# A change to a kernel

A Trainium2 kernel in Tile. Each change is traced through the code before it is run; then its result is given, and at the end why.

## The inputs

From the reference program:

~~~python
kernel_name = 'mk_adj_resnorm_d2_adj_1024_1dfe27'
def setup_inputs(seed: int = 0):
    np.random.seed(seed)
    _w = jnp.asarray
    def _rec_inputs():
        import jax
        import jax.numpy as jnp
        _gk = jax.random.key(seed)
        x = 7.22e-05 + 1 * jax.random.normal(jax.random.fold_in(_gk, 1), (2708, 1024), jnp.float32)
        _a = jax.random.bernoulli(jax.random.fold_in(_gk, 2), 0.00295421, (2708, 2708))
        _a = jnp.logical_or(_a, jnp.swapaxes(_a, -1, -2))
        _a = jnp.logical_or(_a, jnp.eye(2708, dtype=bool))
        adj = _a.astype(jnp.int32)
        return x, adj
    x, adj = _rec_inputs()
    def _L0_gnn_setup():
        import jax, jax.numpy as jnp
        import numpy as np
        N, D, O = (8192, 1024, 1024)
        key = jax.random.key(seed)
        ks = jax.random.split(key, 6)
        s = 1.0 / np.sqrt(D)
        x = jax.random.normal(ks[0], (N, D), dtype=jnp.float32)
        adj = jax.random.randint(ks[1], (N, N), 0, 2, dtype=jnp.int32)
        Wf = jax.random.normal(ks[2], (D, D), dtype=jnp.float32) * s
        Wg = jax.random.normal(ks[3], (D, D), dtype=jnp.float32) * s
        W = jax.random.normal(ks[4], (D, O), dtype=jnp.float32) * s
        bf = jnp.zeros((D,), dtype=jnp.float32)
        bg = jnp.zeros((D,), dtype=jnp.float32)
        bW = jnp.zeros((O,), dtype=jnp.float32)
        return {'x': x, 'adj': adj, 'Wf': Wf, 'bf': bf, 'Wg': Wg, 'bg': bg, 'W': W, 'bW': bW}
    _L0_gnn_all = _L0_gnn_setup()
    _L0_gnn_in = {k: v for k, v in _L0_gnn_all.items() if k in ('Wf', 'bf', 'Wg', 'bg', 'W', 'bW', )}
    del _L0_gnn_all
    def _L1_gnn_setup():
        import jax, jax.numpy as jnp
        import numpy as np
        N = 8192
        F_IN = 1024
        F_OUT = 1024
        ALPHA = 0.2
        NEG_INF = -9000000000000000.0
        key = jax.random.key(seed)
        k0, k1, k2, k3, k4 = jax.random.split(key, 5)
        input = jax.random.normal(k0, (N, F_IN), dtype=jnp.float32)
        W = jax.random.normal(k1, (F_IN, F_OUT), dtype=jnp.float32) * np.sqrt(2.0 / (F_IN + F_OUT)).astype(np.float32)
        a1 = jax.random.normal(k2, (F_OUT, 1), dtype=jnp.float32) * 0.05
        a2 = jax.random.normal(k3, (F_OUT, 1), dtype=jnp.float32) * 0.05
        adj = jax.random.randint(k4, (N, N), 0, 2, dtype=jnp.int32)
        return {'input': input, 'adj': adj, 'W': W, 'a1': a1, 'a2': a2}
    _L1_gnn_all = _L1_gnn_setup()
    _L1_gnn_in = {k: v for k, v in _L1_gnn_all.items() if k in ('W', 'a1', 'a2', )}
    del _L1_gnn_all
    return {
        "x": x,
        "adj": adj,
        "L0_gnn_Wf": _L0_gnn_in["Wf"],
        "L0_gnn_bf": _L0_gnn_in["bf"],
        "L0_gnn_Wg": _L0_gnn_in["Wg"],
        "L0_gnn_bg": _L0_gnn_in["bg"],
        "L0_gnn_W": _L0_gnn_in["W"],
        "L0_gnn_bW": _L0_gnn_in["bW"],
        "L1_gnn_W": _L1_gnn_in["W"],
        "L1_gnn_a1": _L1_gnn_in["a1"],
        "L1_gnn_a2": _L1_gnn_in["a2"],
    }
~~~

## The kernel

This version passes the check below. Parts that the changes do not touch are left out, as marked.

~~~python
from contextlib import ExitStack
import concourse.bass as bass
import concourse.tile as tile
from concourse import mybir
from concourse.masks import make_identity
from concourse._compat import with_exitstack
F32 = mybir.dt.float32
BF16 = mybir.dt.bfloat16
I32 = mybir.dt.int32
AF = mybir.ActivationFunctionType
ALU = mybir.AluOpType
AX = mybir.AxisListType
# ... lines 13 to 43 left out
class InOrder:
    def __init__(self, tc, engine):
        self.tc, self.engine, self.last = tc, engine, None
    def __getattr__(self, name):
        op = getattr(self.engine, name)
        def run(*args, **kwargs):
            made = self.tc.keep_in_program_order(op(*args, **kwargs))
            if self.last is not None:
# ... lines 52 to 80 left out
def listed_path(ctx, tc, x, adj, Wf, bf, Wg, bg, W, bW, W1, a1, a2, out):
    nc = tc.nc
    P = 128
    N, D = x.shape
    KC = D // P
    H = D // 512
    TW = D + 4
    NB = (N + P - 1) // P
    nsize = [min(P, N - P * b) for b in range(NB)]
    NG = (N + 31) // 32
    nrows = [32] + [P] * (NB - 1)
# ... lines 92 to 95 left out
    Q = 4
    assert len(TILES) == NG == 4 * NB - 3 and max(TILES) <= QT
    R0, R1 = 20, 33
    covers = lambda r: next(g for g in range(1, NG + 1, 4) if sum(TILES[:g]) >= r)
    NSL0 = covers(R1)
    pe, dve, act, pool, sp = (InOrder(tc, e) for e in (nc.tensor, nc.vector, nc.scalar, nc.gpsimd, nc.sync))
    const = ctx.enter_context(tc.tile_pool(name="const", bufs=1))
    small = ctx.enter_context(tc.tile_pool(name="small", bufs=3))
    dram = ctx.enter_context(tc.tile_pool(name="dram", bufs=1, space=bass.MemoryType.DRAM))
    ps_t = ctx.enter_context(tc.tile_pool(name="ps_t", bufs=2, space=bass.MemoryType.PSUM))
    ps_m = ctx.enter_context(tc.tile_pool(name="ps_m", bufs=2, space=bass.MemoryType.PSUM))
    ps_s = ctx.enter_context(tc.tile_pool(name="ps_s", bufs=1, space=bass.MemoryType.PSUM))
# ... lines 108 to 110 left out
    ident = const.tile([P, P], F32, name="ident")
    make_identity(nc, ident)
# ... lines 113 to 117 left out
    rep = const.tile([P, Q, 32], F32, name="rep")
    quad = const.tile([P, Q], F32, name="quad")
    nc.gpsimd.memset(quad, 0.0)
    for q in range(Q):
        rows = slice(32 * q, 32 * q + 32)
        nc.gpsimd.tensor_copy(stack[rows], ident[rows, rows])
        nc.gpsimd.memset(quad[rows, q:q + 1], 1.0)
    for q in range(Q):
        nc.gpsimd.tensor_copy(rep[:, q, :], stack)
    rep = rep.rearrange("p q i -> p (q i)")
# ... lines 128 to 142 left out
    def gather(engine, dst, table, idx, rows=N):
        return engine.indirect_dma_start(
            out=dst, out_offset=None, in_=table,
            in_offset=bass.IndirectOffsetOnAxis(ap=idx, axis=0), bounds_check=rows - 1, oob_is_err=False)
    wm = ctx.enter_context(tc.tile_pool(name="wm", bufs=1))
    M = wm.tile([P, KC, D], F32, name="M")
    rb = wm.tile([P, D], F32, name="rb")
    u1b = wm.tile([P, D], F32, name="u1b")
    u2b = wm.tile([P, D], F32, name="u2b")
    NSEG, SEG = 20, 136
    NCL = QT + 1
    with tc.tile_pool(name="pre", bufs=1) as pre:
# ... lines 155 to 191 left out
        def fill_highs():
# ... lines 193 to 195 left out
            for n, a, b in BLOCKS:
                for k, (g0, g1) in ((0, a), (2, b)):
# ... lines 198 to 200 left out
                    else:
                        for i, g in enumerate((g0, g1)):
                            nc.gpsimd.memset(h[:, at:at + 1, k + i:k + i + 1], float(g))
                at += n
        with tc.tile_pool(name="adjp", bufs=3) as adjp, tc.tile_pool(name="cands", bufs=2) as cands, \
                tc.tile_pool(name="wt", bufs=1) as wt, tc.tile_pool(name="stage", bufs=3) as stage:
            def row_parts(rest, dst):
                for i in range(3):
                    t = pre.tile([1, 512], BF16, name="part", bufs=2)
                    nc.gpsimd.tensor_copy(t, rest)
                    nc.gpsimd.dma_start(dst[i:i + 1], t)
# ... lines 212 to 222 left out
            def load_weights(upto):
                while len(loaded) < min(upto, len(order)):
                    w, k = order[len(loaded)]
                    t = stage.tile([P, D], F32, name="rows")
                    act.dma_start(t, w[k * P:(k + 1) * P, :])
                    loaded.append(t)
            at = iter(range(len(order)))
            def turned(dst):
                n = next(at)
                load_weights(n + 3)
                t = loaded[n]
                for k0 in range(0, KC, 4):
                    pt = ps_t.tile([P, 4, P], F32, name="pt")
                    for i in range(4):
                        pe.transpose(pt[:, i, :], t[:, (k0 + i) * P:(k0 + i + 1) * P], ident)
                    act.copy(dst[:, k0:k0 + 4, :], pt)
            def weights():
# ... lines 240 to 243 left out
                def m_product(k, h):
                    pm = ps_m.tile([P, H, 512], F32, name="pm")
# ... lines 246 to 248 left out
                    late.append(lambda: act.copy(M[:, k, h * 512:(h + 1) * 512], pm[:, 0, :]))
                def c_product(h):
                    half = slice(h * 512, (h + 1) * 512)
                    pm = ps_m.tile([P, H, 512], F32, name="pm")
# ... lines 253 to 257 left out
                    def take():
                        crow = pre.tile([1, 512], F32, name="rest", bufs=3)
                        act.copy(crow, pm[0:1, 0, :])
                        act.copy(rb[64:128, half], pm[64:128, 0, :])
                        for q in range(2):
                            act.copy(rb[32 * q:32 * q + 32, half], pm[64 + 32 * q:96 + 32 * q, 0, :])
                        row_parts(crow, c3[:, half])
                    late.append(take)
                def u_product(h, wT):
                    half = slice(h * 512, (h + 1) * 512)
                    pm = ps_m.tile([P, H, 512], F32, name="pm")
# ... lines 269 to 272 left out
                    def take():
                        for j, u in enumerate((u1b, u2b)):
                            mine, other = 64 * j, 64 - 64 * j
                            act.copy(u[mine:mine + 64, half], pm[mine:mine + 64, 0, :])
                            for q in (0, 32):
                                act.copy(u[other + q:other + q + 32, half], pm[mine + q:mine + q + 32, 0, :])
                    late.append(take)
                four = pre.tile([32, P], F32, name="four")
                for i, v in enumerate((bg, bf, a1, a2)):
# ... lines 282 to 287 left out
                pt = ps_t.tile([P, 4, P], F32, name="pt")
                pe.transpose(pt[:, 0, :32], four, ident[:32, :32])
                act.copy(cols.rearrange("p v k -> p (v k)"), pt[:, 0, :32])
                yield
                WgT[1] = half_tile()
                for k in range(KC):
# ... lines 294 to 298 left out
                    if k in (2, 5):
                        half = slice(k // 3 * 512, k // 3 * 512 + 512)
# ... lines 301 to 303 left out
                    yield
# ... lines 305 to 309 left out
                pt = ps_t.tile([P, 4, P], F32, name="pt")
                pe.matmul(pt[:, 0, 0:1], ones.to_broadcast([P, P]), t1, start=True, stop=True)
                act.copy(s0, pt[:, 0, 0:1])
                yield
                W1T = None
                for k in range(KC):
# ... lines 316 to 320 left out
                    yield
                flush()
                c_product(1)
                yield
# ... lines 325 to 329 left out
                yield
                flush()
                u_product(1, W1T)
                yield
                flush()
            def lists(b):
# ... lines 336 to 340 left out
                for cut in ([slice(0, 10 * SEG), slice(10 * SEG, N)] if b == 0 else [slice(0, N)]):
# ... lines 342 to 357 left out
            def keep_lists(b):
                n = nsize[b]
                act.activation(PL[:n, b], L[:n, b].rearrange("p (t q) -> p q t", q=Q), AF.Relu,
                                     scale=-1.0, bias=none[:n])
                act.dma_start(LD.rearrange("(n q) t -> n (q t)", q=Q)[b * P:b * P + n, :],
                                    PL[:n, b].rearrange("p q t -> p (q t)"))
            steps = weights()
            for b in range(NB):
# ... lines 366 to 370 left out
                if b > 0:
                    next(steps, None)
            for b in range(NB - 3, NB):
                keep_lists(b)
            for _ in steps:
# ... lines 376 to 385 left out
        pt = ps_t.tile([P, 4, P], F32, name="pt")
        pe.matmul(pt[:, 0, :NCL], lower, sumb[:, 0, :], start=True, stop=False)
        pe.matmul(pt[:, 0, :NCL], onesb, sumb[:, 1, :], start=False, stop=True)
        same = pre.tile([P, NB, NB], F32, name="same")
        nc.vector.tensor_tensor(same, bc(cls, 2, [P, NB, NB]), bc(cls, 1, [P, NB, NB]), op=ALU.is_equal)
# ... lines 391 to 405 left out
        act.activation(low4[:, :, 0, :], low, AF.Copy, scale=part4)
# ... lines 407 to 412 left out
        pt = ps_t.tile([P, 4, P], F32, name="pt")
# ... lines 414 to 419 left out
        pt = ps_t.tile([P, 4, P], F32, name="pt")
        pe.matmul(pt[:, 0, :NG], rep[:64], at64, start=True, stop=True)
        nc.vector.tensor_scalar(ids[:32, 0:1], pt[:32, 0, 0:1], 0.25, None, op0=ALU.mult)
        nc.vector.tensor_scalar(idq, pt[:, 0, :NG], qcol, None, op0=ALU.add)
        for q in range(Q):
            rows = slice(32 * q, 32 * q + 32)
            nc.vector.tensor_scalar(ids[rows, 1:], pt[rows, 0, 1:NG].rearrange("p (b g) -> p g b", g=Q)[:, q, :],
# ... lines 427 to 434 left out
    def turn(rows, n, dst, halves=False):
        pts = []
        for k0 in range(0, KC, 4):
            pt = ps_t.tile([P, 4, P], F32, name="pt")
            at = slice(64, 64 + n) if halves and k0 and n < P else slice(0, n)
            for k in range(4):
                pe.transpose(pt[:, k, :n], rows[at, (k0 + k) * P:(k0 + k + 1) * P], ident[at, at])
            pts.append(pt)
        yield
        for k0, pt in zip(range(0, KC, 4), pts):
            if halves and k0 and n == P:
                for a, b in ((0, 64), (64, 0)):
                    act.copy(dst[:, k0:k0 + 4, a:a + 64], pt[:, :, b:b + 64])
            else:
                act.copy(dst[:, k0:k0 + 4, :n], pt[:, :, :n])
    def product(n, xT, w, row=None):
        pm = ps_m.tile([P, H, 512], F32, name="pm")
        for h in range(H):
            half_product(pm, h, n, xT, w, row)
        return pm
    def half_product(pm, h, n, xT, w, row=None):
        c = slice(h * 512, (h + 1) * 512)
        if row is not None:
            pe.matmul(pm[:n, h, :], ones3[row:row + 3, :n], rows3[row:row + 3, c], start=True, stop=False)
        for k in range(KC):
            pe.matmul(pm[:n, h, :], xT[:, k, :n], w[:, k, c],
                      start=(row is None and k == 0), stop=(k == KC - 1))
    def two_products(n, xT, w, row=None):
        halves = [ps_m.tile([P, H, 512], F32, name="pm") for h in range(H)]
        for h in range(H):
            half_product(halves[h], h, n, xT, w, row)
        return halves
    def split_product(xT, w, parts, row=None, pm=None):
        pm = ps_m.tile([P, H, 512], F32, name="pm") if pm is None else pm
        for h in range(H):
            c = slice(h * 512, (h + 1) * 512)
            if row is not None:
                pe.matmul(pm[:32, h, :], ones3[row:row + 3, :32], rows3[row:row + 3, c], start=True, stop=False)
            for k in range(KC // Q):
                for p in range(Q):
                    i = p * KC // Q + k
                    pe.matmul(pm[32 * p:32 * p + 32, h, :], xT[:, i, :32], w[:, i, c],
                              start=(k == 0 and (row is None or p > 0)), stop=(k + 1 == KC // Q))
        yield
        act.copy(parts, flat(pm))
        yield
        pm = ps_m.tile([P, H, 512], F32, name="pm")
        for h in range(H):
            pe.matmul(pm[:, h, :], rep, parts[:, h * 512:(h + 1) * 512], start=True, stop=True)
        return pm
    def whole(steps):
        while True:
            try:
                next(steps)
# ... lines 489 to 495 left out
    def norm(z, n, made=None):
        st = small.tile([P, H, 6], F32, name="bst")
        mv = small.tile([P, 2], F32, name="mv")
        for h in range(H):
            if made is not None:
                made(h)
            dve.bn_stats(st[:n, h, :], z[:n, h * 512:(h + 1) * 512])
        dve.bn_aggr(mv[:n], st[:n])
        var, r, t = (small.tile([P, 1], F32, name=s) for s in ("var", "rstd", "newton"))
        dve.tensor_scalar(var[:n], mv[:n, 1:2], EPS, None, op0=ALU.add)
        ri, ti = r.bitcast(I32), t.bitcast(I32)
        dve.tensor_scalar(ti[:n], var.bitcast(I32)[:n], 1, None, op0=ALU.logical_shift_right)
        dve.tensor_scalar(ri[:n], ti[:n], -1.0, float(0x5F3759DF), op0=ALU.mult, op1=ALU.add)
        for _ in range(3):
# ... lines 510 to 512 left out
        sh = small.tile([P, 1], F32, name="sh")
        dve.tensor_scalar(sh[:n], mv[:n, 0:1], r[:n], -1.0, op0=ALU.mult, op1=ALU.mult)
        yield
        act.activation(z[:n, :D], z[:n, :D], AF.Identity, bias=sh[:n], scale=r[:n])
    MOST = max(sum(TILES[g] for g in gs) for gs in groups)
    HALF = max(sum(TILES[g] for g in gs[k:k + 2]) for gs in groups for k in (0, 2))
    class Unit:
        pass
    def cut(most, turns, order):
        units, at = [], 0
        for i, b in enumerate(order):
            u = Unit()
            u.b, u.gs, u.at = b, groups[b], at
            u.G, u.T, u.n = len(u.gs), max(TILES[g] for g in u.gs), nrows[b]
            u.tiles = [(k, g, t) for k, g in enumerate(u.gs) for t in range(TILES[g])]
            u.col = {(k, t): m for m, (k, g, t) in enumerate(u.tiles)}
            u.tiles.sort(key=lambda m: (m[0] // turns, m[2]))
            u.sc = scores[i % 2][:, :u.G, :u.T]
            assert len(u.tiles) <= min(most, MOST)
            at += len(u.tiles)
            units.append(u)
        return units
    class Layer:
        def __init__(self, units, rings, width, table, stp, flight=None):
            self.flight, self.issued = flight, []
            self.units, self.table, self.width, self.stp = units, table, width, stp
            self.first = {g: i for i, g in enumerate(g for u in units for g in u.gs)}
            self.slots = [(t, i) for t in rings for i in range(t.shape[1])]
            self.count = len(self.slots)
            self.order = [(u, g, t) for u in units for _, g, t in u.tiles]
            assert all(self.first[g] < NSL0 for _, g, _ in self.order[:self.count])
            self.next, self.free, self.most = 0, set(), len(self.order)
        def rows(self, m):
            t, k = self.slots[m % self.count]
            return t[:, k, :self.width]
        def gathers(self):
            while self.next < min(self.most, len(self.order)) and (self.next < self.count or self.next - self.count in self.free):
                u, g, t = self.order[self.next]
                idx = SL[:, g, t:t + 1] if self.next >= self.count else SL0[:, self.first[g], t:t + 1]
                made = gather(pool, self.rows(self.next), self.table, idx)
                if self.flight is not None:
# ... lines 554 to 558 left out
                    self.issued.append(made.ins.name)
                self.next += 1
        def soft(self, u):
            sc, shape = u.sc, [P, u.G, u.T]
            mq = small.tile([P, Q], F32, name="mq")
            dve.tensor_reduce(mq[:, :u.G], sc, AX.X, ALU.max)
            m4 = small.tile([32, Q, Q], F32, name="m4")
            for q in range(Q):
                dve.tensor_copy(m4[:, :u.G, q], mq[32 * q:32 * q + 32, :u.G])
            m1 = small.tile([32, Q], F32, name="m1")
            dve.tensor_reduce(m1[:, :u.G], m4[:, :u.G, :], AX.X, ALU.max)
            for q in range(Q):
                dve.tensor_copy(mq[32 * q:32 * q + 32, :u.G], m1[:, :u.G])
            dve.tensor_tensor(sc, sc, mq[:, :u.G].unsqueeze(2).to_broadcast(shape), op=ALU.subtract)
            act.activation(sc, sc, AF.Exp)
            u.st = self.stp.tile([P, MOST, 32], F32, name="st")
            k = 0
            while k < u.G:
                n, t = 1, TILES[u.gs[k]]
                while k + n < u.G and TILES[u.gs[k + n]] == t:
                    n += 1
                c, some = u.col[k, 0], [P, n, t, 32]
                dve.tensor_tensor(u.st[:, c:c + n * t, :].rearrange("p (g t) i -> p g t i", g=n),
# ... lines 582 to 584 left out
            u.rs = small.tile([P, Q], F32, name="rs")
            dve.tensor_reduce(u.rs[:, :u.G], sc, AX.X, ALU.add)
        def sums(self, u, po, hooks, y):
            pt = ps_t.tile([P, 4, P], F32, name="pt")
            place = lambda k, h: 32 * ((k + 2 * h) % 4)
            for h in range(H):
                for k in range(u.G):
                    j = place(k, h)
                    pe.matmul(pt[j:j + 32, 0, h:h + 1], stack, u.rs[:, k:k + 1], start=True, stop=True)
            ri = small.tile([P, H], F32, name="ri")
            spans = [(slice(0, P), slice(0, H))] if u.G == 4 else \
                [(slice(j, j + 32), slice(h, h + 1)) for h in range(H) for j in (place(0, h),)]
            for rows, h in spans:
                dve.reciprocal(ri[rows, h], pt[rows, 0, h])
            index = {(k, t): m for m, (k, g, t) in enumerate(u.tiles)}
            queues = []
            for c in range(4):
                two = [(k, h) for h, k in enumerate((c, (c + 2) % 4)) if k < u.G]
                queues.append([(k, h, t) for t in range(u.T) for k, h in two if t < TILES[u.gs[k]]])
            done, halves = 0, {}
            while any(queues):
                now = [q.pop(0) for q in queues if q]
                for k, h, t in now:
                    j = place(k, h)
                    pe.matmul(po[j:j + 32, h, :], u.st[:, u.col[k, t], :],
                              self.rows(u.at + index[k, t])[:, h * 512:(h + 1) * 512],
                              start=(t == 0), stop=(t == TILES[u.gs[k]] - 1))
                for k, h, t in now:
                    halves[k, t] = halves.get((k, t), 0) + 1
                    if halves[k, t] == H:
                        self.free.add(u.at + index[k, t])
                        self.gathers()
                        for f in hooks.get(done, []):
                            f()
                        done += 1
            for k, fs in sorted(hooks.items()):
                if k >= done:
                    for f in fs:
                        f()
            for h in range(H):
                rows = slice(0, P) if u.G == 4 else slice(place(0, h), place(0, h) + 32)
                c = slice(h * 512, (h + 1) * 512)
                act.activation(y[rows, c], po[rows, h, :], AF.Copy, scale=ri[rows, h:h + 1])
    def masked(u, ks=None):
        k, n = (0, u.G) if ks is None else (ks[0], len(ks))
# ... lines 630 to 636 stand in the diff
            sc, shape = u.sc[:, k0:k0 + n, :], [P, n, u.T]
            def across(src, op):
                r4 = small.tile([32, Q, Q], F32, name="r4")
                for q in range(Q):
                    dve.tensor_copy(r4[:, :n, q], src[32 * q:32 * q + 32, :n])
                r1 = small.tile([32, Q], F32, name="r1")
                dve.tensor_reduce(r1[:, :n], r4[:, :n, :], AX.X, op)
                return r1
            mq = small.tile([P, Q], F32, name="mq")
            dve.tensor_reduce(mq[:, :n], sc, AX.X, ALU.max)
            m1 = across(mq, ALU.max)
            for q in range(Q):
                dve.tensor_copy(mq[32 * q:32 * q + 32, :n], m1[:, :n])
            dve.tensor_tensor(sc, sc, mq[:, :n].unsqueeze(2).to_broadcast(shape), op=ALU.subtract)
            act.activation(sc, sc, AF.Exp)
            u.st[k0] = self.stp.tile([P, HALF, 32], F32, name="st")
            at = 0
            for k in ks:
                t = TILES[u.gs[k]]
                some = [P, t, 32]
                dve.tensor_tensor(u.st[k0][:, at:at + t, :], sc[:, k - k0, :t].unsqueeze(2).to_broadcast(some),
                                  stack.unsqueeze(1).to_broadcast(some), op=ALU.mult)
                at += t
            rs = small.tile([P, Q], F32, name="rs")
# ... lines 661 to 671 stand in the diff
                col[k] = at
                at += TILES[u.gs[k]]
            index = {(k, t): m for m, (k, g, t) in enumerate(u.tiles)}
            for t in range(max(TILES[u.gs[k]] for k in ks)):
                for k in ks:
                    n = TILES[u.gs[k]]
# ... lines 678 to 692 stand in the diff
    def spread(v, n, name):
        qd = small.tile([P, Q], F32, name=name)
        dve.tensor_scalar(qd[:n], quad[:n], v, None, op0=ALU.mult)
        return qd
    ring = ctx.enter_context(tc.tile_pool(name="ring", bufs=1)).tile([P, R0, TW], F32, name="ring")
    with ExitStack() as s0s:
        new_pool = lambda name, bufs: s0s.enter_context(tc.tile_pool(name=name, bufs=bufs))
        Wt = new_pool("w0", 1).tile([P, KC, D], F32, name="Wt")
        tp, frp = new_pool("tp", 2), new_pool("frp", Q)
        stp, xp, yp, jp = (new_pool(n, 1) for n in ("stp0", "xp", "yp", "jp0"))
        zs = new_pool("zp", 1).tile([P, TW], F32, name="z")
        seq = [1, 0, *range(2, NB)]
        units = cut(R0, 2, seq)
        lay = Layer(units, [ring], D, x, stp)
        xb, q, qd, F, Fr, xTs, yTs, Wp, y, Z = ({} for _ in range(10))
        def load_x(b):
            xb[b] = xp.tile([P, D], F32, name="xb") if b > 0 else zs[:, :D]
            gather(pool, xb[b][:nrows[b]], x, ids[:nrows[b], b:b + 1])
        def dot(a, v, n, col):
            j = jp.tile([P, D], BF16, name="j")
            dve.scalar_tensor_tensor(j[:n], a, 1.0, v[:n], op0=ALU.mult, op1=ALU.mult, accum_out=col)
        def q_dot(b):
            n = nrows[b]
            qs = small.tile([P, 1], F32, name="qs")
            dot(xb[b][:n], rb, n, qs[:n])
            qd[b] = spread(qs[:n], n, "qd")
        def q_spread(b):
            n = nrows[b]
            pt = ps_t.tile([P, 4, P], F32, name="pt")
            pe.matmul(pt[:, 0, :Q], rep[:n], qd.pop(b)[:n], start=True, stop=True)
            yield
            q[b] = small.tile([P, Q], F32, name="q")
            dve.tensor_scalar(q[b], pt[:, 0, :Q], s0, None, op0=ALU.add)
        def x_turn(b):
            xTs[b] = tp.tile([P, KC, P], F32, name="xT")
            for _ in turn(xb[b], nrows[b], xTs[b]):
                pass
        def f_product(b):
            F[b] = product(nrows[b], xTs.pop(b), M, 0)
        def replicate(b, k):
            Fr[b, k] = frp.tile([P, D], F32, name="Fr")
            for p in range(Q):
                act.copy(Fr[b, k][32 * p:32 * p + 32, :], flat(F[b])[32 * k:32 * k + 32, :])
        def dots(u, lo, hi):
            for m in range(lo, hi):
                k, g, t = u.tiles[m]
                dot(lay.rows(u.at + m), Fr[u.b, k], P, u.sc[:, k, t:t + 1])
        def soft(u):
            dve.tensor_tensor(u.sc, u.sc, q[u.b][:, :u.G].unsqueeze(2).to_broadcast([P, u.G, u.T]), op=ALU.add)
            dve.scalar_tensor_tensor(u.sc, u.sc, 0.0, masked(u), op0=ALU.max, op1=ALU.add)
            lay.soft(u)
        def load_residual(b):
            t, at = lay.slots[(lay.next + b + 2 - NB) % lay.count]
            Z[b] = zs if b + 2 < NB else t[:, at, :]
            gather(pool, Z[b][:nrows[b], :D], x, ids[:nrows[b], b:b + 1])
        def close(b):
            n, m, z = nrows[b], valid[b], Z.pop(b)
            pm = Wp.pop(b)
            def add(h):
                c = slice(h * 512, (h + 1) * 512)
# ... lines 753 to 755 left out
            steps = norm(z, n, None if b + 1 < NB else add)
            next(steps)
            yield
            for _ in steps:
                pass
            sp.dma_start(X1S[start[b]:start[b] + m, :], z[:m, :D])
            yield
            dot(z[:n, :D], u2b, n, z[:n, D:D + 1])
            dot(z[:n, :D], u1b, n, f1[:n, b:b + 1])
            yield
            if z is not zs:
                pool.memset(z[:, D + 1:], 0.0)
            scatter(T1[:, :], ids[:m, b:b + 1], z[:m])
        def first_gathers(g0, g1):
            at = lay.first[g0]
            dve.tensor_scalar(SL0[:, at:at + g1 - g0], SL[:, g0:g1, :], float(N - 1), None, op0=ALU.min)
            lay.gathers()
# ... lines 773 to 778 left out
        lay.most = len(units[0].tiles) // 2
# ... lines 780 to 782 left out
        next(spread1)
        load_x(2)
        lay.most = len(units[0].tiles)
        lay.gathers()
        load_lists(2)
        lay.most += len(units[1].tiles)
        first_gathers(0, 1)
        x_turn(0)
        halves = two_products(P, xTs.pop(1), M, 0)
        pool.memset(zs[:, D:], 0.0)
        load_lists(3)
        next(spread0)
        for steps in (spread1, spread0):
            for _ in steps:
                pass
        xTs[2] = tp.tile([P, KC, P], F32, name="xT")
        turn2 = turn(xb[2], nrows[2], xTs[2])
        next(turn2)
        small_f = split_product(xTs.pop(0), M, yp.tile([P, D], F32, name="y"), 0,
                                ps_s.tile([P, H, 512], F32, name="po"))
        next(small_f)
        for k in range(Q):
            Fr[1, k] = frp.tile([P, D], F32, name="Fr")
        for ks in ((0, 1), (2, 3)):
            for h in range(H):
                c = slice(h * 512, (h + 1) * 512)
                for k in ks:
                    for p in range(Q):
                        act.copy(Fr[1, k][32 * p:32 * p + 32, c], halves[h][32 * k:32 * k + 32, h, :])
            for _ in turn2:
                pass
        next(small_f)
# ... lines 815 to 819 left out
        next(spread2)
        Fr[0, 0] = zs[:, :D]
        act.copy(Fr[0, 0], flat(whole(small_f)))
        act.dma_start(Wt, W.rearrange("(k p) d -> p k d", p=P))
        dots(units[0], 0, len(units[0].tiles))
        lay.most = len(lay.order)
        for g in range(5, max(g for _, g, _ in lay.order[:lay.count]) + 1, 4):
            first_gathers(g, g + 4)
        soft(units[0])
        for _ in spread2:
            pass
        closing, loaded = iter(()), 3
        for k, u in enumerate(units):
# ... lines 833 to 837 left out
            po = ps_s.tile([P, H, 512], F32, name="po")
            y[b] = yp.tile([P, D], F32, name="y")
            if back is not None:
                for _ in yTs[back][1]:
                    pass
            reps = list(range(len(nxt.gs))) if nxt is not None and not first else []
            for r in reps[:1]:
                replicate(nxt.b, r)
            next(closing, None)
            if loaded is not None:
                q_dot(loaded)
                loaded = None
            next(closing, None)
            for r in reps[1:3]:
                replicate(nxt.b, r)
            if nxt is None:
                for _ in closing:
                    pass
                Wp[back] = product(P, yTs.pop(back)[0], Wt, 32)
            lay.sums(u, po, {12: [lambda s=closing: [None for _ in s]]}, y[b])
            closing = iter(())
            if ahead is not None and not first:
# ... lines 860 to 863 left out
            if back is not None and nxt is not None:
# ... lines 865 to 871 left out
            spreading = iter(())
            if ahead is not None and not first:
                spreading = q_spread(ahead)
                next(spreading)
            for r in reps[3:]:
                replicate(nxt.b, r)
            if ahead is not None and not first:
                f_product(ahead)
            if ahead == NB - 1:
                sp.dma_start(M, W1.rearrange("(k p) d -> p k d", p=P))
            yT = tp.tile([P, KC, P], F32, name="xT")
            steps = turn(y[b], nrows[b], yT, halves=True)
            next(steps)
            yTs[b] = yT, steps
            if k + 2 == NB:
                for _ in steps:
                    pass
            if k + 4 < NB and not first:
                load_lists(seq[k + 4])
            if nxt is not None:
                dots(nxt, 0, len(nxt.tiles))
            for _ in spreading:
                pass
            if nxt is not None:
                soft(nxt)
            if back is not None:
                closing = close(back)
                next(closing)
        b = NB - 1
        load_residual(b)
        for _ in yTs[b][1]:
            pass
        Wp[b] = two_products(P, yTs.pop(b)[0], Wt, 32)
        for _ in closing:
            pass
        for _ in close(b):
# ... lines 908 to 914 stand in the diff
        order1 = sorted(range(NB), key=lambda b: (sum(TILES[g] for g in groups[b]), b))
        units = cut(R1, 2, order1)
        for u in units:
            u.st, u.ri = {}, {}
        lay = Halves(units, [ring, more], TW, T1[:, :], stp, 5)
        done1 = {b: i for i, b in enumerate(order1)}
        for u in units:
# ... lines 922 to 933 stand in the diff
            for k in ks:
                at = [lay.slots[(u.at + m) % lay.count] for m, tile in enumerate(u.tiles) if tile[0] == k]
                t0 = 0
                while t0 < len(at):
                    t, s = at[t0]
                    step = at[t0 + 1][1] - s if t0 + 1 < len(at) and at[t0 + 1][0] is t else 0
                    c = 1
                    while step > 0 and t0 + c < len(at) and at[t0 + c][0] is t and at[t0 + c][1] == s + c * step:
                        c += 1
                    dve.tensor_scalar(u.sc[:, k, t0:t0 + c], t[:, s:s + (c - 1) * step + 1:max(step, 1), D],
                                      f1q[:, u.b, k:k + 1], None, op0=ALU.add)
                    t0 += c
            sc = u.sc[:, ks[0]:ks[0] + len(ks), :]
            dve.scalar_tensor_tensor(sc, sc, SLOPE, sc, op0=ALU.mult, op1=ALU.max)
            dve.tensor_add(sc, sc, off)
            lay.soft(u, ks)
        def close1(b, pm):
            m, z = valid[b], x1[done1[b] % 3]
            sp.dma_start(z[:m], X1S[start[b]:start[b] + m, :])
            last = b == order1[-1]
            def add(h):
                c = slice(h * 512, (h + 1) * 512)
                dve.scalar_tensor_tensor(z[:m, c], pm[h][:m, h, :], 0.0, z[:m, c], op0=ALU.max, op1=ALU.add)
            if not last:
                dve.scalar_tensor_tensor(z[:m], flat(pm)[:m], 0.0, z[:m], op0=ALU.max, op1=ALU.add)
            for _ in norm(z, m, add if last else None):
                pass
            yield
            scatter(out, ids[:m, b:b + 1], z[:m])
        over = ovp.tile([P, NG, QT], F32, name="over")
        def mark_over(b):
            for g in groups[b]:
                if g == 0:
                    for q in range(Q):
                        pool.memset(over[32 * q:32 * q + valid[0], 0, TILES[0]:], 1.0)
                elif TILES[g] < QT:
                    pool.memset(over[:, g, TILES[g]:], 1.0)
        def count_over():
            dve.scalar_tensor_tensor(over, SL, float(N), over, op0=ALU.is_lt, op1=ALU.mult)
            dve.tensor_reduce(bad[:, 0:1], over, AX.XY, ALU.add)
            dve.tensor_reduce(bad[:, 0:1], bad, AX.X, ALU.add)
            pt = ps_t.tile([P, 4, P], F32, name="pt")
            pe.matmul(pt[0:1, 0, 0:1], bad[:, 0:1], ones, start=True, stop=True)
            act.copy(flag, pt[0:1, 0, 0:1])
        parts = [(u, ks) for u in units for ks in (((0, 1), (2, 3)) if u.G == Q else ((0,),))]
# ... lines 979 to 994 stand in the diff
            closing = iter(())
# ... lines 996 to 1018 stand in the diff
                        mark_over(i)
                if k == NB // 2 + 1:
                    count_over()
                if k + 2 == NB:
                    unfit = nc.values_load(flag[0:1, 0:1])
            if made is not None:
                closing = close1(*made)
# ... lines 1026 to 1039 stand in the diff
            pass
    return unfit
@with_exitstack
def general_path(
    ctx: ExitStack,
    tc: tile.TileContext,
    x: bass.AP,
    adj: bass.AP,
    Wf: bass.AP,
    bf: bass.AP,
    Wg: bass.AP,
    bg: bass.AP,
    W: bass.AP,
    bW: bass.AP,
    W1: bass.AP,
    a1: bass.AP,
    a2: bass.AP,
    out: bass.AP,
):
    nc = tc.nc
    P = 128
    N, D = x.shape
    KC = D // P
    H = D // 512
    size = split_nodes(N)
    NB = len(size)
    off = [sum(size[:i]) for i in range(NB)]
    groups = []
    for i in range(NB):
        if groups and len(groups[-1]) < 4 and size[groups[-1][0]] >= size[i] and (
                size[groups[-1][0]] == size[i] or i == NB - 1):
            groups[-1].append(i)
        else:
            groups.append([i])
# ... lines 1074 to 1076 left out
    const = ctx.enter_context(tc.tile_pool(name="const", bufs=1))
    small = ctx.enter_context(tc.tile_pool(name="small", bufs=2))
    dram = ctx.enter_context(tc.tile_pool(name="dram", bufs=1, space=bass.MemoryType.DRAM))
    ps_m = ctx.enter_context(tc.tile_pool(name="ps_m", bufs=2, space=bass.MemoryType.PSUM))
    ps_t = ctx.enter_context(tc.tile_pool(name="ps_t", bufs=2, space=bass.MemoryType.PSUM))
    ps_o = ctx.enter_context(tc.tile_pool(name="ps_o", bufs=2, space=bass.MemoryType.PSUM))
# ... lines 1083 to 1086 left out
    G = const.tile([P, KC * N], F32, name="G")
    gT = G.rearrange("p (k n) -> p k n", k=KC)
    ident = const.tile([P, P], F32, name="ident")
    make_identity(nc, ident)
# ... lines 1091 to 1096 left out
    turn = [0]
    def evac(dst, src):
        turn[0] += 1
        if turn[0] % 2:
            nc.vector.tensor_copy(dst, src)
        else:
            nc.scalar.copy(dst, src)
    def transpose_rows(rows, n, dst):
        for k0 in range(0, KC, 4):
            pt = ps_t.tile([P, 4, P], F32, name="pt")
            for k in range(4):
                nc.tensor.transpose(pt[:, k, :n], rows[:n, (k0 + k) * P:(k0 + k + 1) * P], ident[:n, :n])
            evac(dst[:, k0:k0 + 4, :n], pt[:, :, :n])
    with tc.tile_pool(name="wring", bufs=8) as wring, tc.tile_pool(name="bwp", bufs=1) as bwp:
        wf = G[:, 0:KC * D].rearrange("p (k d) -> p k d", k=KC)
# ... lines 1112 to 1114 left out
        def load_x(i):
            xs = G[:, xs0 + (i % NXS) * D:xs0 + (i % NXS + 1) * D]
            nc.sync.dma_start(xs[:size[i]], x[off[i]:off[i] + size[i], :])
            return xs
        def x_group(g):
            rows = [load_x(i) for i in groups[g]]
            for i, r in zip(groups[g], rows):
                transpose_rows(r, size[i], VT[:, i])
        def f_group(g):
            ib, w = groups[g], size[groups[g][0]]
            nb = len(ib)
            st = G[:, stage0 + (g % 2) * 4 * D:stage0 + (g % 2 + 1) * 4 * D].rearrange(
                "p (b k n) -> p b k n", b=4, k=KC)
            for o in range(KC):
                pm = ps_m.tile([P, 512], F32, name="pm")
# ... lines 1130 to 1133 left out
                nc.scalar.activation(st[:, :nb, o, :w], pm[:, :nb * w].rearrange("p (b n) -> p b n", b=nb),
                                     AF.Identity, bias=bft[:, o:o + 1])
            for b, i in enumerate(ib):
                nc.gpsimd.dma_start(
                    fts[i * P:(i + 1) * P, :].rearrange("p (k n) -> p k n", k=KC)[:, :, :size[i]],
                    st[:, b, :, :size[i]])
# ... lines 1140 to 1154 left out
        for o in range(KC):
            t = wring.tile([P, KC, P], F32, tag="w", name="wg")
            nc.sync.dma_start(t, Wg[:, o * P:(o + 1) * P].rearrange("(k p) d -> p k d", p=P))
            wg.append(t)
        ww = []
        for o in range(KC):
# ... lines 1161 to 1163 left out
                pm = ps_m.tile([P, 512], F32, name="pm")
# ... lines 1165 to 1171 left out
            ww.append(t)
        for i in range(NB):
            n = size[i]
            po = ps_o.tile([P, H, 512], F32, name="po")
            for h in range(H):
                nc.tensor.matmul(po[:n, h, :], ident[:H, h:h + 1].to_broadcast([H, n]), bw2,
                                 start=True, stop=False)
                for k in range(KC):
                    nc.tensor.matmul(po[:n, h, :], VT[:, i, k, :n], ww[k][:, h * 512:(h + 1) * 512],
                                     start=False, stop=(k == KC - 1))
            for h in range(H):
                evac(V[:n, i, h * 512:(h + 1) * 512], po[:n, h, :])
    att = ctx.enter_context(tc.tile_pool(name="att", bufs=2))
# ... lines 1185 to 1196 left out
    def soft(i):
        n = size[i]
        NM[i] = small.tile([P, 1], F32, name="nm")
        RS[i] = small.tile([P, 1], F32, name="rs")
        nc.vector.tensor_reduce(NM[i][:n], S[i][:n], AX.X, ALU.max, negate=True)
        nc.scalar.activation(S[i][:n], S[i][:n], AF.Exp, bias=NM[i][:n], accum_out=RS[i][:n])
    def attend(i, hooks):
        n = size[i]
        po = ps_o.tile([P, H, 512], F32, name="po")
        def turn_group(q):
            pt = ps_t.tile([P, 4, P], F32, name="pt")
            for b, j in enumerate(groups[q]):
                nc.tensor.transpose(pt[:size[j], b, :n], S[i][:n, off[j]:off[j] + size[j]], ident[:n, :n])
            st = att.tile([P, 4, P], F32, name="sT")
            jn = [size[j] for j in groups[q]]
            if len(set(jn)) == 1:
                evac(st[:jn[0], :len(jn), :n], pt[:jn[0], :len(jn), :n])
            else:
                for b, m in enumerate(jn):
                    evac(st[:m, b, :n], pt[:m, b, :n])
            return st
        st = turn_group(0)
        for q in range(NG):
            nxt = turn_group(q + 1) if q + 1 < NG else None
            for b, j in enumerate(groups[q]):
                for h in range(H):
                    nc.tensor.matmul(po[:n, h, :], st[:size[j], b, :n], V[:size[j], j, h * 512:(h + 1) * 512],
# ... lines 1224 to 1226 left out
            st = nxt
        return po
    def finish(i, po, xt, zt, res, dst, relu):
        n = size[i]
        rows = slice(off[i], off[i] + n)
        nc.sync.dma_start(xt[:n], res[rows, :])
        ri = small.tile([P, 1], F32, name="ri")
        nc.vector.reciprocal(ri[:n], RS[i][:n])
        st = small.tile([P, H, 6], F32, name="bst")
        mv = small.tile([P, 2], F32, name="mv")
        for h in range(H):
            c = slice(h * 512, (h + 1) * 512)
            if relu:
                nc.scalar.activation(zt[:n, c], po[:n, h, :], AF.Relu, scale=ri[:n])
                nc.vector.tensor_add(zt[:n, c], zt[:n, c], xt[:n, c])
            else:
                nc.vector.scalar_tensor_tensor(zt[:n, c], po[:n, h, :], ri[:n], xt[:n, c],
                                               op0=ALU.mult, op1=ALU.add)
            nc.vector.bn_stats(st[:n, h, :], zt[:n, c])
        nc.vector.bn_aggr(mv[:n], st[:n])
        sd = small.tile([P, 1], F32, name="sd")
# ... lines 1248 to 1250 left out
        nc.gpsimd.dma_start(dst[rows, :], zt[:n])
# ... lines 1252 to 1258 left out
            pm = ps_m.tile([P, 512], F32, name="pm")
# ... lines 1260 to 1264 left out
    w1 = G[:, 0:KC * D].rearrange("p (k d) -> p k d", k=KC)
    at = KC * D
    f2b = G[:, at:at + N]
    at += N
    rot = [G[:, at + b * D:at + (b + 1) * D] for b in range(4)]
    at += 4 * D
    a1b, a2b = (G[:, at + b * D:at + (b + 1) * D] for b in range(2))
    at += 2 * D
    xT1 = [G[:, at + b * D:at + (b + 1) * D].rearrange("p (k n) -> p k n", k=KC) for b in range(2)]
    at += 2 * D
    junk = G[:, at:at + D]
# ... lines 1276 to 1278 left out
    for i in range(NB):
# ... lines 1280 to 1288 left out
        po = attend(i, hooks)
        finish(i, po, S[i][:, D:2 * D], S[i][:, 0:D], x, x1s, False)
# ... lines 1291 to 1295 left out
    for i in range(NB):
# ... lines 1297 to 1299 left out
        po = ps_o.tile([P, H, 512], F32, name="po")
        for h in range(H):
            for k in range(KC):
                nc.tensor.matmul(po[:n, h, :], xT1[i % 2][:, k, :n], w1[:, k, h * 512:(h + 1) * 512],
                                 start=(k == 0), stop=(k == KC - 1))
        for h in range(H):
            evac(V[:n, i, h * 512:(h + 1) * 512], po[:n, h, :])
# ... lines 1307 to 1309 left out
        pt = ps_t.tile([P, 4, P], F32, name="pt")
        nc.tensor.transpose(pt[:, 0, :n], f2[:n, i:i + 1].to_broadcast([n, P]), ident[:n, :n])
# ... lines 1312 to 1324 left out
    for i in range(NB):
        hooks = {}
        if i + 1 < NB:
            for g in range(NG):
                hooks.setdefault(g // 2, []).append(lambda g=g: score1(i + 1, g))
            hooks.setdefault((NG + 1) // 2, []).append(lambda: soft(i + 1))
        po = attend(i, hooks)
        finish(i, po, rot[i % 2], rot[2 + i % 2], x1s, out, True)
# ... lines 1333 to 1335 left out
def kernel(**inputs):
# ... lines 1337 to 1343 left out
    for name in _INS:
        a = _np.ascontiguousarray(inputs[name])
        arrays[f"in_{name}_dram"] = a
        args.append(nc.dram_tensor(f"in_{name}_dram", a.shape, _mybir.dt.from_np(a.dtype), kind="ExternalInput").ap())
    for i, (shape, dtype) in enumerate(_OUTS):
        dt = _mybir.dt.from_np(_np.dtype(dtype))
        args.append(nc.dram_tensor(f"out_{i}_dram", shape, dt, kind="ExternalOutput").ap())
# ... lines 1351 to 1355 left out
~~~

## The check

Each version is built for the chip and then run in the instruction-level simulator with its race detector on. The run must end, and the outputs must be finite and agree with the reference within bounds. A version can fail by a data race, a semaphore race, a deadlock, NaN or inf, wrong values, a read of memory that it has not written, or a refusal by the build. The simulator fills memory that was never written with NaN and refuses most reads of bytes that still belong to an earlier tile. Tile gives a tile its slot at its first write; tiles of one tag take their slots in the order in which the code first writes them, while other ready work may be reordered; a deadlock over slots is found when the kernel is built.

## Change 1, to the kernel above

~~~diff
--- before.py
+++ after.py
@@ -630,7 +630,7 @@
         o = small.tile([P, Q, QT], F32, name="off")[:, :n, :u.T]
         dve.tensor_scalar(o, SL[:, u.gs[k]:u.gs[k] + n, :u.T], float(N), -1e30, op0=ALU.is_ge, op1=ALU.mult)
         return o
-    place = lambda k, h: 32 * ((k + 2 * h) % 4)
+    place = lambda k, h: 32 * (k % 2 + 2 * h)
     class Halves(Layer):
         def soft(self, u, ks):
             k0, n = ks[0], len(ks)
@@ -661,11 +661,11 @@
             dve.tensor_reduce(rs[:, :n], sc, AX.X, ALU.add)
             r1 = across(rs, ALU.add)
             dve.reciprocal(r1[:, :n], r1[:, :n])
-            u.ri[k0] = small.tile([P, H], F32, name="ri")
+            u.ri[k0] = small.tile([P, 1], F32, name="ri")
             for h in range(H):
                 for k in ks:
                     j = place(k, h)
-                    dve.tensor_copy(u.ri[k0][j:j + 32, h:h + 1], r1[:, k - k0:k - k0 + 1])
+                    dve.tensor_copy(u.ri[k0][j:j + 32], r1[:, k - k0:k - k0 + 1])
         def sums(self, u, po, ks):
             st, at, col = u.st[ks[0]], 0, {}
             for k in ks:
@@ -678,15 +678,25 @@
                     if t < n:
                         for h in range(H):
                             j = place(k, h)
-                            pe.matmul(po[j:j + 32, h, :], st[:, col[k] + t, :],
+                            pe.matmul(po[j:j + 32], st[:, col[k] + t, :],
                                       self.rows(u.at + index[k, t])[:, h * 512:(h + 1) * 512],
                                       start=(t == 0), stop=(t == n - 1))
             self.free.update(u.at + m for (k, t), m in index.items() if k in ks)
+        def spans(self, ks):
+            return [slice(0, P)] if len(ks) == 2 else [slice(place(ks[0], h), place(ks[0], h) + 32) for h in range(H)]
         def out(self, u, po, ks, y):
+            for rows in self.spans(ks):
+                act.activation(y[rows], po[rows], AF.Copy, scale=u.ri[ks[0]][rows])
+        def turn(self, y, ks, dst):
+            pts = []
+            for rows in self.spans(ks):
+                pts.append(ps_t.tile([P, 4, P], F32, name="pt"))
+                for c in range(4):
+                    pe.transpose(pts[-1][:, c, rows], y[rows, c * P:(c + 1) * P], ident[rows, rows])
+            yield
+            n = 32 * len(ks)
             for h in range(H):
-                j = place(ks[0], h)
-                rows, c = slice(j, j + 32 * len(ks)), slice(h * 512, (h + 1) * 512)
-                act.activation(y[rows, c], po[rows, h, :], AF.Copy, scale=u.ri[ks[0]][rows, h:h + 1])
+                act.copy(dst[:, 4 * h:4 * h + 4, 32 * ks[0]:32 * ks[0] + n], pts[h % len(pts)][:, :, 64 * h:64 * h + n])
     def load_lists(b):
         for g in groups[b]:
             gather(pool, SL[:, g, :], LD[:, :], idq[:, g:g + 1], N * Q)
@@ -908,7 +918,8 @@
             pass
     with ExitStack() as s1s:
         new_pool = lambda name, bufs: s1s.enter_context(tc.tile_pool(name=name, bufs=bufs))
-        tp, yp, ovp = (new_pool(n, 1) for n in ("tp1", "yp1", "ovp"))
+        tp, yp = (new_pool(n, 2) for n in ("tp1", "yp1"))
+        ovp = new_pool("ovp", 1)
         stp = new_pool("stp1", 3)
         x1 = [rb, u1b, u2b]
         more = new_pool("ring1", 1).tile([P, R1 - R0, TW], F32, name="more")
@@ -922,12 +933,12 @@
             g, at = u.gs[0], lay.first[u.gs[0]]
             if u.at < lay.count:
                 dve.tensor_scalar(SL0[:, at:at + u.G], SL[:, g:g + u.G, :], float(N - 1), None, op0=ALU.min)
-        fq = ovp.tile([P, NB, Q], F32, name="fq")
+        fq = u2b[:, :NB * Q].rearrange("p (b q) -> p b q", b=NB)
         f1q = ovp.tile([P, NB, Q], F32, name="f1q")
         dve.tensor_tensor(fq, f1.unsqueeze(2).to_broadcast([P, NB, Q]), quad.unsqueeze(1).to_broadcast([P, NB, Q]),
                           op=ALU.mult)
         pt = ps_t.tile([P, 4, P], F32, name="pt")
-        pe.matmul(pt[:, 0, :Q * NB], rep, fq.rearrange("p b q -> p (b q)"), start=True, stop=True)
+        pe.matmul(pt[:, 0, :Q * NB], rep, u2b[:, :NB * Q], start=True, stop=True)
         dve.tensor_copy(f1q.rearrange("p b q -> p (b q)"), pt[:, 0, :Q * NB])
         def scores1(u, ks):
             off = masked(u, ks)
@@ -979,16 +990,23 @@
         lay.gathers()
         pool.memset(over, 0.0)
         scores1(*parts[0])
-        closing, pieces, whole_y = iter(()), [], None
-        def piece(b, yT, h, pm):
+        closing, pieces, turning = iter(()), [], None
+        banks = ps_s.tile([P, H, 512], F32, name="po")
+        yT = {}
+        def piece(b, h, pm):
             if h == 0:
                 pm.append(ps_m.tile([P, H, 512], F32, name="pm"))
-            half_product(pm[0], h, nrows[b], yT, M)
+            half_product(pm[0], h, nrows[b], yT[b], M)
             return (b, pm[0]) if h + 1 == H else None
-        for n, (u, ks) in enumerate(parts):
+        def turn_half(u, ks, y):
             b = u.b
             if ks[0] == 0:
-                po = ps_s.tile([P, H, 512], F32, name="po")
+                yT[b] = tp.tile([P, KC, P], F32, name="yT")
+            steps = lay.turn(y, ks, yT[b])
+            next(steps)
+            return steps
+        for n, (u, ks) in enumerate(parts):
+            b, po = u.b, banks[:, n % 2, :]
             lay.sums(u, po, ks)
             for _ in closing:
                 pass
@@ -996,23 +1014,20 @@
             lay.gathers()
             made = pieces.pop(0)() if pieces else None
             steps = iter(())
-            if whole_y is not None:
-                c, yc = whole_y
-                yT = tp.tile([P, KC, P], F32, name="yT")
-                steps = turn(yc, nrows[c], yT, halves=True)
-                next(steps)
-                pm = []
-                pieces += [lambda c=c, yT=yT, h=h, pm=pm: piece(c, yT, h, pm) for h in range(H)]
-                whole_y = None
+            if turning is not None:
+                v, kv, _ = turning
+                steps = turn_half(*turning)
+                if kv[-1] + 1 == v.G:
+                    pm = []
+                    pieces += [lambda c=v.b, h=h, pm=pm: piece(c, h, pm) for h in range(H)]
             if n + 1 < len(parts):
                 scores1(*parts[n + 1])
-            if ks[0] == 0:
-                y = yp.tile([P, D], F32, name="y1")
+            y = yp.tile([P, 512], F32, name="y1")
             lay.out(u, po, ks, y)
             for _ in steps:
                 pass
+            turning = u, ks, y
             if ks[-1] + 1 == u.G:
-                whole_y = b, y
                 k = done1[b]
                 for i in (2 * k, 2 * k + 1):
                     if i < NB:
@@ -1026,14 +1041,13 @@
                 next(closing)
         while pieces:
             made = pieces.pop(0)()
-        yT = tp.tile([P, KC, P], F32, name="yT")
-        for _ in turn(y, nrows[b], yT, halves=True):
+        for _ in turn_half(*turning):
             pass
         for _ in closing:
             pass
         closing = close1(*made)
         next(closing)
-        prod = two_products(P, yT, M)
+        prod = two_products(P, yT[b], M)
         for _ in closing:
             pass
         for _ in close1(b, prod):
~~~

### Trace

1. The hunks in order.
   - `place` becomes `32 * (k % 2 + 2 * h)`.
   - `u.ri` shrinks to [P, 1], under tag `ri` of `small`.
   - `Halves.sums` writes `po[j:j + 32]`, with `po` now one bank.
   - `spans`, `out` and `turn` are new or rewritten, using `pt` tiles of `ps_t`.
   - `tp1` and `yp1` get 2 bufs, and `ovp` keeps 1.
   - `fq` moves into `u2b[:, :88]`.
   - The loop takes `banks` once, uses `banks[:, n % 2, :]`, keeps a dict `yT`, allocates `y1` as [P, 512] per part, and carries `turning` across trips.
   - The tail turns the last half and multiplies `yT[b]`.

2. Placement. N = 2708 gives NB = 22 and NG = 85. Unit 0 has G = 1 and the others have G = 4. For `ks = (0, 1)`, k=0 goes to rows 0 (h=0) and 64 (h=1), and k=1 goes to rows 32 and 96. For `(2, 3)`, k=2 repeats rows 0/64 and k=3 repeats 32/96. For `(0,)`, the rows are 0 and 64. Within one part no two (k, h) pairs share a quadrant.

3. Do four open accumulation groups in one bank clear each other's bits? Each matmul writes [32, 512] fp32, exactly 2 KiB, in its own quadrant. The Trainium skill's PSUM page puts the zero region at bank × written quadrants, so `start=(t == 0)` at row 64 leaves rows 0 to 31 alone. All four read K = 128, so they are column tiles of one row span. The page allows different column tiles in one bank. The groups stay separate.

4. Scale. `u.ri[k0][j:j + 32]` gets `r1[:, k - k0]`, a [32, 1] source into a [32, 1] destination. A pair fills rows 0 to 127. A single fills 0:32 and 64:96. `out` reads `u.ri[...][rows]` over `spans`, either `slice(0, P)` or exactly those two pieces. No unwritten row of `ri`, `po` or `y` is read. Tag `ri` has 3 slots: the soft of part n+1 writes one while part n's is still needed, which makes two live.

5. Transposes. Rows 0:64 of `y` hold features 0..511 and rows 64:128 hold 512..1023.
   - For a pair, `pts[0][:, c, row] = y[row, 128c + p]`. Then `dst[:, 4h:4h+4, 32*ks[0]:+64]` takes `pts[0][:, :, 64h:64h+64]`. Chunk 4h+c is feature 512h + 128c + p. Column 32·ks[0] + 32(k%2) + i equals 32k + i for k = 0..3, so the node order is kept.
   - For the single, `pts[h]` holds columns 64h:64h+32, and `h % 2` selects it with n = 32. `half_product` then reads `xT[:, k, :32]`, all written.

6. Are two row tiles written to one bank in the single case? Input rows 0:32 and 64:96 are different row tiles, but `pts.append(ps_t.tile(...))` runs once per span. Each [P, 4, 128] fp32 tile fills one bank, so they lie in separate banks. `ident[64:96, 64:96]` is a 32×32 identity on the same start partition as `y[64:96]`.

7. First trips.
   - n=0: bank 0 is summed, `turning` is None, and `y` is written.
   - n=1: bank 1 is summed and `turn_half` takes `yT[b0]`. `kv[-1] + 1 == 1` queues two pieces, and both copies drain before the trip ends.
   - n=2: piece h=0 reads `yT[b0]`, already copied. Part (0,1) of unit 1 goes into the second `yT` slot. `sums` reuses bank 0, whose reader `lay.out` was issued at n=0.
   - n=3: piece h=1 returns `(b0, pm)`. Part (2,3) is turned and two pieces are queued. `close1` consumes `pm`.
   - n=4: `yT[b2]` needs the slot of `yT[b0]`, last read by n=3's piece, earlier in the code.

8. Middle trips. Unit i has parts 2i−1 and 2i. Its pieces are queued at 2i+1 and run at 2i+2 and 2i+3. `yT` of unit i+2 is first written at 2i+4, after the last read. `y1` of part n replaces part n−2's, whose transposes were issued at n−1. Each `pt` is drained in its trip, including before `count_over`. `pm` is read by `close1` before the next pair's first piece. Every slot's last access therefore precedes its successor's first write in code order, so no circular wait over slots appears.

9. Last trip. There are 43 parts. n=42 runs h=0 for unit 20 and turns unit 21's (0,1), queuing nothing. The `while` then runs h=1 and sets `made`. `turn_half(*turning)` fills columns 64:128 of `yT[b]`. The outer `b` is unit 21's, because `turn_half` has its own local `b`. `close1(*made)` is advanced before `two_products` takes two `pm` slots, so unit 20's reader already stands. Both halves of `yT[b]` are complete.

10. Bank pairing. `act` reads bank n%2 while `pe` may sum into the other bank. Reuse two parts later must wait on that read, an order Tile derives from overlapping accesses. PSUM is 2 + 4 + 2 = 8 banks, unchanged. The earlier `po` tile's readers in layer 0 precede the first write to `banks`.

11. `fq` in `u2b`. Is `u2b` still needed? Its layer 0 reader is `dot(z[:n, :D], u2b, ...)` in `close`, exhausted before this block. The multiply writes 88 columns on all 128 partitions and the matmul reads the same 88. Next, `x1[2]` is loaded by `close1` of the third unit, long after, and that write is ordered behind the matmul by overlap. The flat slice and the rearranged view are one layout.

12. Space. `tp1` gains 4096 B, `yp1` stays at 2 × 2048 B, and `ovp` loses 352 B. The layer 0 scope holds 71,696 + 128·MOST bytes. The layer 1 scope holds 66,096 + 340·QT + 384·HALF. TILES and QT are in left-out lines, so the total cannot be formed, but the two scopes are close and nothing printed shows an overflow.

13. Weighing. No printed line gives a fault. The riskiest access is four interleaved groups in one bank, alternating over two banks. It is closed by `place` giving each its own quadrant, and by `lay.out` preceding the bank's reuse. The residual doubt is the SBUF sum. The version is expected to pass.

Verdict before the run: it passes the check (chance of passing: 87 in 100).

### Result

The version passed the check. It also gave the right result on a Trainium2 chip.

## Why change 1 passed

A near version failed with a data race:

~~~text
PsumBankConflict: PSUM bank conflict (core 0): PE WRITE(pt_8998) and the earlier PE WRITE(pt_8998) both use PSUM bank 1, partitions 0-31, and nothing orders them: the earlier instruction is PE instruction #2700 and engine PE is only synchronized with PE instructions through #2680. PSUM collision: two Tensor Engine matmuls from different row tiles (stationary operands at SBUF partitions 0 and 64, tiling mode 32x128) write the same PSUM bank quadrant (partitions 0-127 and 0-127) without ordering. The PE array runs different row tiles of one tiling mode concurrently; on trn2 this is NRT error 1004 (PSUM_COLLISION) at 4 or more fp32 columns per matmul and silently wrong sums at 1-2 columns.
[cut]
~~~

From that version to this one:

~~~diff
--- before.py
+++ after.py
@@ -689,12 +689,13 @@
                 act.activation(y[rows], po[rows], AF.Copy, scale=u.ri[ks[0]][rows])
         def turn(self, y, ks, dst):
-            pt = ps_t.tile([P, 4, P], F32, name="pt")
+            pts = []
             for rows in self.spans(ks):
+                pts.append(ps_t.tile([P, 4, P], F32, name="pt"))
                 for c in range(4):
-                    pe.transpose(pt[:, c, rows], y[rows, c * P:(c + 1) * P], ident[rows, rows])
+                    pe.transpose(pts[-1][:, c, rows], y[rows, c * P:(c + 1) * P], ident[rows, rows])
             yield
             n = 32 * len(ks)
             for h in range(H):
-                act.copy(dst[:, 4 * h:4 * h + 4, 32 * ks[0]:32 * ks[0] + n], pt[:, :, 64 * h:64 * h + n])
+                act.copy(dst[:, 4 * h:4 * h + 4, 32 * ks[0]:32 * ks[0] + n], pts[h % len(pts)][:, :, 64 * h:64 * h + n])
     def load_lists(b):
         for g in groups[b]:
~~~

The easiest place to break is the unit with one group, where `spans` gives two pieces, rows 0 to 31 and 64 to 95. `turn` transposes each piece with `y[rows, ...]` as an operand, so the array works in two row tiles, at partitions 0 and 64. Each transpose writes all 128 output partitions.

The near version took one `pt` before the loop. A [P, 4, P] fp32 tile is 2048 bytes per partition, one PSUM bank. Both row tiles wrote that bank at different columns, with only queue order between them. The message names this: PE writes to one `pt` from stationary operands at partitions 0 and 64, mode 32x128, nothing ordering them. The deciding rule, that different row tiles may not access one bank at the same time, is in the message and in the Trainium skill's PSUM page; they agree.

Here `pts.append(ps_t.tile(...))` runs once per span, so each row tile has its own bank, and `pts[h % len(pts)]` reads the right one. A pair has the single span `slice(0, P)`, one K = 128 row tile, and keeps one bank. In `sums` every matmul contracts over all 128 partitions, so the four groups in a bank differ only in column tile and output quadrant.

The trace in hindsight. The forecast was right. Step 6 decided it: it asked about two row tiles in one bank and closed the question with the per-span `ps_t.tile`, exactly where the near version differs. The recounts agree: 43 parts, 8 PSUM banks, 66,096 and 71,696 fixed bytes. Step 2's G = 1 for unit 0 rests on the left-out `groups` and `TILES`; step 12 left the SBUF sum open for the same reason. The pass settles that the space suffices and that no cycle over slots exists.

To carry over. When a change transposes or multiplies from partial partition ranges, list the start partition of each operand: on trn2, pieces in different row tiles of one tiling mode may not write the same PSUM bank quadrant without an explicit ordering, even if their columns are disjoint and they share the PE queue.
